# A change to a kernel

A Trainium2 kernel in raw Bass. Each change is traced through the code before it is run; then its result is given, and at the end why.

## The inputs

From the reference program:

~~~python
kernel_name = 'mk_lm_tower_d2_tok_ids2048_r4_48239a'
~~~

The reference program's inputs, by name, type and shape:

~~~text
x: int32 [8, 256]
L0_tok_Wq: float32 [4, 512, 128]
L0_tok_Wk: float32 [4, 512, 128]
L0_attn_Wr: float32 [2048, 512]
L0_attn_Wk: float32 [2048, 512]
L0_attn_Wv: float32 [2048, 512]
L0_attn_Wo: float32 [512, 2048]
L0_attn_time_decay: float32 [16, 128]
L0_attn_time_first: float32 [16, 128]
L0_attn_time_mix_k: float32 [1, 1, 512]
L0_attn_time_mix_v: float32 [1, 1, 512]
L0_attn_time_mix_r: float32 [1, 1, 512]
L0_ffn_w1: float32 [2048, 512]
L0_ffn_b1: float32 [2048]
L0_ffn_w2: float32 [512, 2048]
L0_ffn_b2: float32 [512]
L1_attn_Wq: float32 [512, 2048]
L1_attn_Wk: float32 [512, 2048]
L1_attn_Wv: float32 [512, 2048]
L1_attn_Wo: float32 [2048, 512]
L1_ffn_lut: float32 [16]
L1_ffn_gate_idx: int32 [1376, 512]
L1_ffn_up_idx: int32 [1376, 512]
L1_ffn_down_idx: int32 [512, 1376]
~~~

## The kernel

This version passes the check below. Parts that the changes do not touch are left out, as marked.

~~~python
from contextlib import ExitStack
import concourse.bass as bass
from concourse import mybir
ALU = mybir.AluOpType
ACT = mybir.ActivationFunctionType
AX = mybir.AxisListType
F32 = mybir.dt.float32
F16 = mybir.dt.float16
BF16 = mybir.dt.bfloat16
I32 = mybir.dt.int32
I16 = mybir.dt.int16
P = 128
B, S, D = 8, 256, 512
KT = D // P
NTOK = B * S
NT = NTOK // P
CH = 512
NC = NTOK // CH
TPC = CH // P
LAYERS = 4
HEADS = 16
FF = 2048
GLU = 1376
PW = 2048
EPS = 1e-5
SCALE = float(P) ** -0.5
RG = 2
R_GROUPS = HEADS // RG
F_GROUPS = FF // (4 * P)
M_GROUPS = HEADS // 4
# ... lines 31 to 36 left out
DEC = 256
GDEC_AT = 2 * (2 * G_WIDTH[0] + D_WIDTH[0])
DEC_BLOCKS = GDEC_AT // DEC
GDEC_COLS = G_COLS - GDEC_AT
# ... lines 41 to 47 stand in the diff
P_GL = [n + 2 * M_GROUPS for n in P_MO]
C_MR, C_MK, C_MV, C_DECAY, C_FIRST, C_B1, C_LUT = 0, 4, 8, 12, 28, 44, 60
N_PAR = 76
# ... lines 51 to 53 left out
def build(nc, a):
    with ExitStack() as ctx:
        def sb(name, shape, dt):
            return ctx.enter_context(nc.sbuf_tensor(name, shape, dt))
        def sem(name):
            return ctx.enter_context(nc.semaphore(name))
        h = sb("h", [P, NT, D], F32)
        planes = sb("planes", [P, 6, KT * NTOK], F16)
        wa = sb("wa", [P, 16384], F16)
        stg = sb("stg", [P, 2, PW], F32)
        ident = sb("ident", [P, P], F32)
        identb = sb("identb", [P, P], BF16)
        maskb = sb("maskb", [P, P], BF16)
# ... lines 67 to 73 stand in the diff
        rstd = sb("rstd", [P, NT], F32)
        half = sb("half", [P, TPC], F32)
        wsum = sb("wsum", [P, 8], F32)
        wsc = sb("wsc", [P, 8], F32)
        nmax = sb("nmax", [P, 4], F32)
# ... lines 79 to 81 left out
        ps = ctx.enter_context(nc.psum_tensor("ps", [P, 8, 512], F32))
# ... lines 83 to 86 left out
        def w16(at, n):
            return work[:, at:at + n // 2].bitcast(F16)
        def act_T(plane):
            return planes[:, plane, :].rearrange("p (k t) -> p k t", k=KT)
        tokT = [act_T(0), act_T(1)]
# ... lines 92 to 99 left out
        b2row = planes[:, 4, :].bitcast(F32).rearrange("p (k t) -> p k t", k=KT)[:, 0:2, (NC - 1) * CH // 2:NC * CH // 2]
        tok_tmp = [w32(2560 + i * 512, 512) for i in range(4)]
        stg_full = [sem(f"stg_full{i}") for i in range(2)]
        consts_in, rest_in, b2_in = (sem(x) for x in (
            "consts_in", "rest_in", "b2_in"))
        w_ready = sem("w_ready")
        setup_done, abs_done, wsum_ps, scale_done, b2_added = (sem(x) for x in (
            "setup_done", "abs_done", "wsum_ps", "scale_done", "b2_added"))
        dve_chain, act_chain, pool_chain, dec_chain = (sem(x) for x in (
            "dve_chain", "act_chain", "pool_chain", "dec_chain"))
# ... lines 110 to 119 left out
        ln_stat, ln_rstd, ln_x_ready, ln_T, ln_hi, ln_done = (sem(x) for x in (
            "ln_stat", "ln_rstd", "ln_x_ready", "ln_T", "ln_hi", "ln_done"))
# ... lines 122 to 125 left out
        r_sb, k_sb, kv_sb, scan_done, s_sb, o32_sb, o_hi, o_lo = (sem(x) for x in (
            "r_sb", "k_sb", "kv_sb", "scan_done", "s_sb", "o32_sb", "o_hi", "o_lo"))
        rw_hi, rw_lo, rw_out, rw_acc = (sem(x) for x in (
            "rw_hi", "rw_lo", "rw_out", "rw_acc"))
        rw_stored = [sem(f"rw_stored{i}") for i in range(2)]
        rw_in = [sem(f"rw_in{i}") for i in range(4)]
        wo_ps, wo_acc = (sem(x) for x in (
            "wo_ps", "wo_acc"))
        idx_in, dec_out = (sem(x) for x in (
            "idx_in", "dec_out"))
        gidx_in, gdec_mask, gdec_leaf, gdec_done = (sem(x) for x in (
# ... lines 137 to 145 stand in the diff
            "ga_ps", "up_ps", "silu_sb", "prod_sb", "gl_hi", "gl_lo"))
        out_sem, tick = (sem(x) for x in (
            "out_sem", "tick"))
        te, ve, se, ge = nc.tensor, nc.vector, nc.scalar, nc.gpsimd
        def wait_apart(eng, which, value):
            eng.wait_ge(which, value)
# ... lines 152 to 158 stand in the diff
            at = piece * 2 * PW
            return [slot[:, at:at + n], slot[:, at + PW:at + PW + n]]
        def pe_project(u, bank, done, w, x, between=None):
            for kt in range(KT):
                if kt == 1 and between is not None:
                    between()
                for n, (i, j) in enumerate(PASSES):
                    mm = te.matmul(ps[:, bank, :], w(i, kt), x(j, kt), start=(kt == 0 and n == 0),
                                   stop=(kt == KT - 1 and n == 2))
            mm.then_inc(done, 1)
        def pe_scores(pe, u):
            pe.wait_ge(q_split, u + 1)
            pe.wait_ge(k_split, u + 1)
            for b in range(2):
                t0 = b * S
                first = ps[:, 2, b * P:b * P + P]
                second = ps[:, 3, b * S:b * S + S]
                for n, (i, j) in enumerate(PASSES):
                    te.matmul(first, qs[i][:, t0:t0 + P], ks[j][:, t0:t0 + P], start=(n == 0), stop=False)
                te.matmul(first, identb[:, :], maskb[:, :], start=False, stop=True)
                for n, (i, j) in enumerate(PASSES):
                    te.matmul(second, qs[i][:, t0 + P:t0 + S], ks[j][:, t0:t0 + S], start=(n == 0), stop=False)
                mm = te.matmul(second[:, P:S], identb[:, :], maskb[:, :], start=False, stop=True)
            mm.then_inc(scored, 1)
# ... lines 183 to 195 left out
        def dve_q(dve, u):
            dve.wait_ge(q_hi, u + 1)
            ve.scalar_tensor_tensor(qs[1], ps[:, 0, :], SCALE, qs[0], ALU.mult, ALU.subtract).then_inc(q_split, 1)
        def dve_k(dve, u):
            dve.wait_ge(k_hi, u + 1)
            ve.tensor_tensor(ks[1], ps[:, 1, :], ks[0], ALU.subtract).then_inc(k_split, 1)
        def dve_max(dve, u):
            dve.wait_ge(scored, u + 1)
            ve.tensor_reduce(nmax[:, 0:2], ps[:, 2, 0:S].rearrange("p (b k) -> p b k", b=2), AX.X, ALU.max, negate=True)
            ve.tensor_reduce(nmax[:, 2:4], ps[:, 3, :].rearrange("p (b k) -> p b k", b=2), AX.X, ALU.max, negate=True).then_inc(row_max, 1)
# ... lines 206 to 213 left out
        def dve_norm(dve, u):
            dve.wait_ge(exps, u + 1)
            ve.reciprocal(rinv[:, :], rsum[:, :]).then_inc(inv_sum, 1)
            dve.wait_ge(inv_sum, u + 1)
            for b in range(2):
                x = prob[:, b * 384:b * 384 + P]
                ve.tensor_scalar(x, x, rinv[:, b:b + 1], None, ALU.mult)
                x = prob[:, b * 384 + P:b * 384 + 384]
                last = ve.tensor_scalar(x, x, rinv[:, 2 + b:3 + b], None, ALU.mult)
            last.then_inc(probs, 1)
# ... lines 224 to 245 left out
        def tok_out_mm(pe, u, c, last_layer):
# ... lines 247 to 249 left out
            for n, (kind, i) in enumerate(outs):
# ... lines 251 to 261 left out
                else:
# ... lines 263 to 265 left out
                    for z, (kk, at) in enumerate(terms):
                        for m, (x, y) in enumerate(PASSES):
                            mm = te.matmul(ps[:, bank, :], pT[y][:, b * 384 + at:b * 384 + at + P], encR(x, kk),
# ... lines 269 to 275 left out
        def ln_x(e):
            if 4 <= e < 16:
                return middle(*((0, 2), (0, 3), (1, 0), (1, 1))[e % 4]).rearrange("p (k t) -> p k t", k=2)
            if e < 32:
                x = planes[:, 4 + e % 4 // 2, :].bitcast(F32).rearrange("p (k t) -> p k t", k=KT)
                at = ((NC - 1) * CH if e < 16 else 0) // 2
# ... lines 282 to 288 stand in the diff
            at = kt * NTOK + CH
            return planes[:, plane, at:at + 2 * CH].bitcast(F32)
        def ln_dve_chunk(dve, f, c, chain):
            for j in range(TPC):
                ins = ve.bn_stats(stat[:, j, :], h[:, c * TPC + j, :])
            chain(ins)
            for j in range(TPC):
                ins = ve.bn_aggr(mv[:, c * TPC + j, :], stat[:, j, :])
            chain(ins)
            ve.tensor_scalar(rstd[:, c * TPC:c * TPC + TPC], mv[:, c * TPC:c * TPC + TPC, 1], EPS, None, ALU.add).then_inc(ln_stat, 1)
        def ln_pool_chunk(pool, f, c):
            pool.wait_ge(ln_stat, 4 * f + c + 1)
            r = rstd[:, c * TPC:c * TPC + TPC]
            ge.tensor_tensor(r, r, half[:, :], ALU.pow).then_inc(ln_rstd, 1)
        def ln_dve_x(dve, f, c, j):
            e = 16 * f + 4 * c + j
            tt = c * TPC + j
# ... lines 306 to 309 left out
            ve.tensor_scalar(ln_x(e), h[:, tt, :].rearrange("p (k t) -> p k t", k=2), mv[:, tt, 0:1], rstd[:, tt:tt + 1], ALU.subtract,
                             ALU.mult).then_inc(ln_x_ready, 1)
        def ln_pe(pe, f, c, j):
# ... lines 313 to 319 stand in the diff
        def ln_act(act, f, c, j):
            e = 16 * f + 4 * c + j
            tt = c * TPC + j
            act.wait_ge(ln_T, e + 1)
            src = ln_bank(e).rearrange("p (k t) -> p k t", k=KT)
            se.activation(tokT[0][:, :, tt * P:tt * P + P], src, ACT.Copy).then_inc(ln_hi, 1)
        def ln_dve_lo(dve, f, c, j):
            e = 16 * f + 4 * c + j
            tt = c * TPC + j
            dve.wait_ge(ln_hi, e + 1 - 16)
            src = ln_bank(e).rearrange("p (k t) -> p k t", k=KT)
            ve.tensor_tensor(tokT[1][:, :, tt * P:tt * P + P], src, tokT[0][:, :, tt * P:tt * P + P],
                             ALU.subtract).then_inc(ln_done, 1)
        def ln_chunk(eng, part, f, c):
            for j in range(TPC):
                part(eng, f, c, j)
        def last_pair(eng, p, pairs):
# ... lines 337 to 343 stand in the diff
                mm = te.matmul(ps[:, bank, :], x, y, start=(m == 0), stop=(m == len(pairs) - 1))
            mm.then_inc(wo_ps, 1)
        def accumulate(dve, n, bank, tt):
            dve.wait_ge(wo_ps, n + 5)
            ve.tensor_tensor(h[:, tt, :], ps[:, bank, :], h[:, tt, :], ALU.add).then_inc(wo_acc, 1)
# ... lines 349 to 386 left out
        def rw_wo(q, i, m):
            return rw_part(q, 1, i, 1)[:, m * D:m * D + D]
        def rw_uses(q):
            return RW_SLOT[:q + 1].count(RW_SLOT[q])
# ... lines 391 to 397 stand in the diff
            return nc.s_assert_within(value, 0, most, skip_runtime_bounds_check_because="the last pair skips the branch")
        class Maybe:
# ... lines 400 to 409 left out
        def rw_pe_proj(pe, c, n):
# ... lines 411 to 416 left out
            for what, done, free in ((0, r_ps, r_sb), (1, k2_ps, k_sb), (2, v_ps, kv_sb)):
                if t > 0:
                    pe.wait_ge(free, t)
                for kt in range(KT):
                    for z, (i, j) in enumerate(PASSES):
                        mm = te.matmul(ps[:, what, :], rw_w(q, what, i, kt, m), mix[what][j][:, kt, at:at + CH],
                                       start=(kt == 0 and z == 0), stop=(kt == KT - 1 and z == 2))
                mm.then_inc(done, 1)
        def rw_pe_out(pe, c, n):
            q, m, t = c * R_GROUPS + n // RG, n % RG, c * HEADS + n
            pe.wait_ge(o_lo, t + 1)
            if n == 0 and c > 0:
                pe.wait_ge(rw_acc, TPC * c)
            for j in range(TPC):
                for z, (x, y) in enumerate(PASSES):
                    mm = te.matmul(ps[:, 4 + j, :], oT[t % 4][x][:, j * P:j * P + P], rw_wo(q, y, m),
                                   start=(n == 0 and z == 0), stop=(n == HEADS - 1 and z == 2))
            mm.then_inc(rw_out, 1)
        def rw_pe(pe):
# ... lines 436 to 447 stand in the diff
            if t > 0:
                act.wait_ge(o32_sb, t)
            se.activation(r_buf, ps[:, 0, :], ACT.Sigmoid).then_inc(r_sb, 1)
            act.wait_ge(k2_ps, t + 1)
            if t > 0:
                act.wait_ge(kv_sb, t)
            se.activation(k_buf, ps[:, 1, :], ACT.Copy).then_inc(k_sb, 1)
# ... lines 455 to 468 left out
        def rw_dve(dve, c, n):
# ... lines 470 to 484 left out
            ve.scalar_tensor_tensor(o_buf.rearrange("p (b t) -> p b t", b=2), kv_buf[:, :, 1:257], par[:, C_FIRST + n:C_FIRST + n + 1],
                                    s_buf[:, :, 0:256], ALU.mult, ALU.add).then_inc(s_sb, 1)
            dve.wait_ge(s_sb, t + 1)
            dve.wait_ge(r_sb, t + 1)
            ve.tensor_tensor(o_buf, o_buf, r_buf, ALU.mult).then_inc(o32_sb, 1)
        def rw_dve_lo(dve, t):
            dve.wait_ge(o_hi, t + 1)
            ve.tensor_tensor(oT[t % 4][1], o_buf, oT[t % 4][0], ALU.subtract).then_inc(o_lo, 1)
        def rw_dve_acc(dve, c):
            dve.wait_ge(rw_out, HEADS * (c + 1))
# ... lines 495 to 504 stand in the diff
                for n in range(HEADS):
                    rw_dve(dve, c, n)
# ... lines 507 to 600 left out
        def gdec_pool_split(pool, b):
# ... lines 602 to 605 left out
            ge.tensor_scalar(hi, x, 1.0, 0.0, ALU.mult, ALU.add).then_inc(gsplit, 1)
            pool.wait_ge(gsplit, b + 1)
# ... lines 608 to 681 stand in the diff
        vT = [[planes[:, 4, (q * 2 + i) * 2048:(q * 2 + i) * 2048 + 2048].rearrange("p (t d) -> p t d", t=TPC) for i in range(2)] for q in range(2)]
        oH = [[[planes[:, 5, ((q * 4 + j) * 2 + i) * 512:((q * 4 + j) * 2 + i) * 512 + 512] for i in range(2)] for j in range(4)] for q in range(2)]
        VB, OB, FB = 7, 6, 7
        def mo_u(p, s, j):
            return p * 32 + MU + 4 * s + j
        def mo_q(pe, p, s, j, which, between=None):
            g, c = s // 4, s % 4
            slot = weight_slot("moba", g)
            u = mo_u(p, s, j)
            pe_project(u, which, k_ps if which else q_ps,
                       lambda i, kt: halves(slot, which)[i][:, kt * CH + j * P:kt * CH + j * P + P],
                       lambda i, kt: tokT[i][:, kt, c * CH:c * CH + CH], between)
# ... lines 694 to 700 stand in the diff
                pe.wait_ge(mw_acc, p * 32 + 4 * s + j)
            tt = c * TPC + j
            for kt in range(KT):
                for z, (x, y) in enumerate(PASSES):
                    mm = te.matmul(ps[:, VB, :], tokT[x][:, kt, tt * P:tt * P + P], halves(slot, 2)[y][:, kt * CH:kt * CH + CH],
                                   start=(kt == 0 and z == 0), stop=(kt == KT - 1 and z == 2))
            mm.then_inc(mv_ps, 1)
# ... lines 708 to 715 left out
        TAIL_BANK = [FB, 0, 1, 2]
# ... lines 717 to 725 left out
        def mo_pv(pe, p, s, j):
            u = mo_u(p, s, j)
            pe.wait_ge(pT_split, u + 1)
            for b in range(2):
# ... lines 730 to 732 left out
                for z, (x, y) in enumerate(PASSES):
                    mm = te.matmul(ps[:, OB, b * S + P:b * S + S], vT[s % 2][x][:, 2 * b + 1, j * P:j * P + P],
                                   pT[y][:, b * 384 + S:b * 384 + 384], start=False, stop=(z == 2))
            mm.then_inc(mo_ps, 1)
        def mo_rounds(eng, body):
            with eng.Fori(0, MO_PAIRS) as p:
                for s in range(8):
                    nstep = (p, s + 1) if s < 7 else (p + 1, 0)
                    cond = None if s < 7 else p < MO_PAIRS - 1
                    for j in range(4):
                        nround = (p, s, j + 1) if j < 3 else (*nstep, 0)
# ... lines 744 to 749 stand in the diff
                mo_v(pe, *nstep, j)
            if rcond is None:
                mo_q(pe, *nround, 1, lambda: pe_transpose_probs(pe, u))
            else:
                pe_transpose_probs(pe, u)
                with Maybe(pe, rcond):
                    mo_q(pe, *nround, 1)
            mo_pv(pe, p, s, j)
            with Maybe(pe, (p > 0) if s == 0 else None):
                if s < 7:
                    pe.wait_ge(mv_lo, p * 32 + 4 * (s + 1) + j + 1)
                else:
# ... lines 762 to 766 left out
        def mo_act_v(act, p, s, j):
            n = p * 32 + 4 * s + j
            act.wait_ge(mv_ps, n + 1)
            se.activation(vT[s % 2][0][:, j, :], ps[:, VB, :], ACT.Copy).then_inc(mv_hi, 1)
# ... lines 771 to 784 left out
        def mo_dve_v(dve, p, s, j):
            n = p * 32 + 4 * s + j
            dve.wait_ge(mv_hi, n + 1)
            ve.tensor_tensor(vT[s % 2][1][:, j, :], ps[:, VB, :], vT[s % 2][0][:, j, :], ALU.subtract).then_inc(mv_lo, 1)
        def mo_dve_acc(dve, p, s, tt, bank=FB):
# ... lines 790 to 823 left out
        def gl_pe_proj(pe, t):
# ... lines 825 to 829 left out
            for m in range(G_TILES[g]):
# ... lines 831 to 833 left out
                W = G_TILES[g] * P
# ... lines 835 to 1010 left out
        def steps8(eng, pairs, own, nxt):
            with eng.Fori(0, pairs) as p:
                for s in range(8):
                    if s < 7:
                        nxt(eng, p, s + 1)
                    else:
                        with eng.If(p < pairs - 1):
                            nxt(eng, p + 1, 0)
                    own(eng, p, s)
# ... lines 1020 to 1033 left out
        def _(sp):
# ... lines 1035 to 1049 left out
            def load_ff(i):
                sp.dma_start(stg[:, i % 2, :], a["ff_w"][i]).then_inc(stg_full[i % 2], 16)
# ... lines 1052 to 1057 left out
            for j in range(RW_PIECES):
                sp.wait_ge(rw_lo, j + 1)
                sp.dma_start(rw16[:, j, :], wa[:, j % 2 * 2 * PW:(j % 2 + 1) * 2 * PW]).then_inc(rw_stored[j % 2], 16)
                if j < RW_PIECES - 1:
                    load_rw32(j + 1)
                if j % 4 < 2 and j // 4 * 2 + j % 4 < 2 * F_GROUPS - 1:
                    i = j // 4 * 2 + j % 4
# ... lines 1065 to 1076 stand in the diff
                    sp.wait_ge(rw_out, RG * (before + 1))
                g = q % R_GROUPS
                if RW_SLOT[q] < 2:
                    at = 8192 if RW_SLOT[q] == 0 else 0
                    dst = wa[:, at:at + 8192].rearrange("p (a n) -> p a n", a=2)
                    src = rw16[:, 2 * g:2 * g + 2, :]
                else:
                    x = 2 * RW_SLOT[q] - 2
# ... lines 1085 to 1090 stand in the diff
                sp.wait_ge(dec_chain, i * DEC_OPS + 3 + 1)
                if i < DEC_BLOCKS - 1:
# ... lines 1093 to 1100 stand in the diff
            load_rw(3)
            i, q = 0, 4
            for c in range(NC):
                for n in range(HEADS):
# ... lines 1105 to 1110 left out
                        store_dec(i)
                        i += 1
                    if c == NC - 1 and n < 2:
# ... lines 1114 to 1135 stand in the diff
                    sp.dma_start(stg[:, k, :], a["mo_w"][bass.ds(q * 2 + k, 1)].rearrange("a p n -> (a p) n")).then_inc(stg_full[k], 16)
            sp.wait_ge(dec_out, 16 * DEC_BLOCKS + 16)
            at = 0
            for i in range(6):
                n = (G_WIDTH if i % 3 < 2 else D_WIDTH)[i // 3]
                if i == 5:
                    sp.wait_ge(mo_ps, MO_PAIRS * 32)
                    sp.wait_ge(mw_ps, 8 + MO_PAIRS * 32)
# ... lines 1144 to 1152 left out
        def _(pool):
            def tok_split(i):
                split(pool, i % 2, i // 2, [wa[:, 8192 + x * 4096 + i * 1024:8192 + x * 4096 + i * 1024 + 1024] for x in range(2)], i, 1024)
            def enc_low_rows(c):
                for n in range(TPC):
                    e = 8 * c + 4 + n
                    pool.wait_ge(enc_hi, e + 1)
                    ge.tensor_tensor(enc_dst(e, 1), tok_tmp[e % 4], enc_dst(e, 0), ALU.subtract).then_inc(enc_lo_rows, 1)
            tok_split(0), enc_low_rows(0), enc_low_rows(1), tok_split(1), tok_split(2)
            enc_low_rows(2), tok_split(3), rw_split_pool(pool, 0), enc_low_rows(3)
            for j in range(1, RW_PIECES):
                if j == RW_PIECES - NC:
                    ln_pool_chunk(pool, 0, 0)
                rw_split_pool(pool, j)
# ... lines 1167 to 1194 stand in the diff
                mo_w(g)
            def gl_w(g):
                for k in range(3):
# ... lines 1198 to 1208 left out
        def _(act):
            def encode(c, part):
                for e in range(8 * c + 4 * part, 8 * c + 4 * part + 4):
                    act.wait_ge(enc32, e + 1)
                    se.activation(enc_dst(e, 0), tok_tmp[e % 4], ACT.Copy).then_inc(enc_hi, 1)
# ... lines 1214 to 1217 left out
            act_exp(act, 0)
            tower(act, tok_act, encode)
            se.activation(wtmp[:, :], par[:, C_DECAY:C_DECAY + HEADS], ACT.Exp).then_inc(act_chain, 1)
# ... lines 1221 to 1246 stand in the diff
                gl_act(act, t)
                if t < NC - 1:
                    ln_chunk(act, ln_act, 3, t + 1)
        @block.vector
        def _(dve):
            k = [0]
            def chain(ins):
                k[0] += 1
                ins.then_inc(dve_chain, 1)
                dve.wait_ge(dve_chain, k[0])
# ... lines 1257 to 1263 stand in the diff
            ve.memset(mv[:, :, :], 0.0).then_inc(mw_ps, 8)
            ve.memset(rstd[:, :], 0.0).then_inc(mw_acc, 8)
# ... lines 1266 to 1307 left out
            ve.reciprocal(wsc[:, 4:6], wsc[:, 2:4]).then_inc(scale_done, 1)
            dve.wait_ge(to_free, 4 + 96 + 16)
            dve.wait_ge(rw_lo, RW_PIECES)
            dve.wait_ge(abs_done, 2 * F_GROUPS)
            ve.memset(x_buf(1)[:, :, :, 0:1], 0.0).then_inc(setup_done, 1)
            for b in range(2):
                for x in (kv_buf, s_buf):
                    ins = ve.memset(x[:, b, 0:1], 0.0)
# ... lines 1316 to 1354 stand in the diff
                    with last_pair(dve, p, MO_PAIRS):
                        dve.wait_ge(mw_acc, 8 + 52 + 4 * (s - 5))
                        ln_dve_chunk(dve, 3, s - 5, chain)
            ln_chunk(dve, ln_dve_x, 2, 0)
            ln_chunk(dve, ln_dve_lo, 2, 0)
            ln_chunk(dve, ln_dve_x, 2, 1)
            for j in range(TPC):
                mo_dve_v(dve, 0, 0, j)
            ln_chunk(dve, ln_dve_lo, 2, 1)
            ln_chunk(dve, ln_dve_x, 2, 2)
            dve_q(dve, MU)
            dve_k(dve, MU)
            ln_chunk(dve, ln_dve_lo, 2, 2)
            ln_chunk(dve, ln_dve_x, 2, 3)
            ln_chunk(dve, ln_dve_lo, 2, 3)
            dve_max(dve, MU)
            dve_norm(dve, MU)
            mo_rounds(dve, mo_dve_round)
            ln_chunk(dve, ln_dve_x, 3, 0)
            for tt in range(TPC):
                mo_dve_acc(dve, MO_PAIRS, 0, tt, TAIL_BANK[tt])
            ln_chunk(dve, ln_dve_lo, 3, 0)
# ... lines 1377 to 1401 left out
        def _(pe):
# ... lines 1403 to 1406 left out
            pe.wait_ge(abs_done, 2 * F_GROUPS)
            pe.wait_ge(to_free, 4 + 96 + 16)
# ... lines 1409 to 1441 stand in the diff
            ln_chunk(pe, ln_pe, 3, 0)
            pe.wait_ge(ln_done, 52)
            gl_pe_proj(pe, 0)
            ln_chunk(pe, ln_pe, 3, 1)
            for t in range(len(GL_T)):
                if t < len(GL_T) - 1:
                    if t + 1 < NC:
                        pe.wait_ge(ln_done, 48 + 4 * (t + 2))
# ... lines 1450 to 1453 left out
def kernel(**inputs):
# ... lines 1455 to 1458 left out
    W = {k: np.asarray(v) for k, v in inputs.items()}
# ... lines 1460 to 1483 left out
    parts, at = [], 0
# ... lines 1485 to 1490 left out
    par = flat(cols(W["L0_attn_time_mix_r"]), cols(W["L0_attn_time_mix_k"]), cols(W["L0_attn_time_mix_v"]),
               cols(W["L0_attn_time_decay"]), cols(W["L0_attn_time_first"]), cols(W["L0_ffn_b1"]),
               np.broadcast_to(W["L1_ffn_lut"], (P, 16)))
# ... lines 1494 to 1501 left out
        np.eye(P, dtype=f), np.where(i[None, :] > i[:, None], f(-1e30), f(0)),
        (i[:, None] + P * np.arange(KT)[None, :]).astype(f),
        np.broadcast_to(np.arange(D, dtype=f), (P, D)), flat(rows(enc.T, S)), flat(rows(enc, D))], axis=1)
# ... lines 1505 to 1517 left out
~~~

## The check

Each version is built for the chip and then run in the instruction-level simulator with its race detector on. The run must end, and the outputs must be finite and agree with the reference within bounds. A version can fail by a data race, a semaphore race, a deadlock, NaN or inf, wrong values, a read of memory that it has not written, or a refusal by the build. The simulator fills memory that was never written with NaN and refuses most reads of bytes that still belong to an earlier tile.

## Change 1, to the kernel above

~~~diff
--- before.py
+++ after.py
@@ -41,7 +41,7 @@
 GDEC_BLOCKS = GDEC_COLS // DEC
 RW_PIECES = 2 * R_GROUPS
 RW_UNITS = NC * R_GROUPS
-RW_SLOT = [q % 4 for q in range(RW_UNITS - 4)] + [0, 2, 3, 0]
+RW_SLOT = [(0, 3, 1, 2)[q % 4] for q in range(RW_UNITS - R_GROUPS)] + [(0, 3, 2)[q % 3] for q in range(R_GROUPS)]
 P_RW = LAYERS // 2
 P_FF = [P_RW + RW_PIECES, LAYERS // 2 + 2 * F_GROUPS]
 P_MO = [n + F_GROUPS for n in P_FF]
@@ -67,7 +67,6 @@
         par = sb("par", [P, N_PAR], F32)
         wdec = sb("wdec", [P, HEADS], F32)
         wtmp = sb("wtmp", [P, HEADS], F32)
-        cur = sb("cur", [P, 2, 8], F32)
         lutx = sb("lutx", [P, 8], I32)
         stat = sb("stat", [P, TPC, 6], F32)
         mv = sb("mv", [P, NT, 2], F32)
@@ -137,9 +136,8 @@
             "gidx_in", "gdec_mask", "gdec_leaf", "gdec_done"))
         gsplit, gfree = (sem(x) for x in (
             "gsplit", "gfree"))
-        par_cur = sem("par_cur")
-        h_ps, g32, g_hi, g_lo = (sem(x) for x in (
-            "h_ps", "g32", "g_hi", "g_lo"))
+        h_ps, g32, g_hi, g_lo, ff_out, ff_acc = (sem(x) for x in (
+            "h_ps", "g32", "g_hi", "g_lo", "ff_out", "ff_acc"))
         mv_ps, mv_hi, mv_lo, mo_ps, mo_hi, mo_lo, mw_ps, mw_acc = (sem(x) for x in (
             "mv_ps", "mv_hi", "mv_lo", "mo_ps", "mo_hi", "mo_lo", "mw_ps", "mw_acc"))
         ga_ps, up_ps, silu_sb, prod_sb, gl_hi, gl_lo = (sem(x) for x in (
@@ -152,7 +150,7 @@
             eng.sem_inc(tick, 1)
         def weight_slot(stage, g):
             if stage == "ffn":
-                return wa[:, (g % 2) * 4096:(g % 2) * 4096 + 4096]
+                return wa[:, g * 4096:g * 4096 + 4096]
             b_slot = planes[:, 2:4, :].rearrange("p a b -> p (a b)")
             return b_slot if g % 2 == 0 else wa[:, :]
         def halves(slot, piece, n=PW):
@@ -282,7 +280,7 @@
                 return x[:, 2 * (e % 2):2 * (e % 2) + 2, at:at + CH // 2]
             return w32(5382 + e % 4 * 512, 512).rearrange("p (k t) -> p k t", k=2)
         def ln_bank(e):
-            if 4 <= e < 28:
+            if 4 <= e < 44:
                 return ps[:, 3, :]
             return ps[:, (6 if e < 4 else 4) + e % 2, :]
         def middle(plane, kt):
@@ -313,7 +311,7 @@
             e = 16 * f + 4 * c + j
             pe.wait_ge(ln_x_ready, e + 1)
             if e >= 2:
-                pe.wait_ge(ln_done, e if 4 <= e < 28 else e - 1)
+                pe.wait_ge(ln_done, e if 4 <= e < 44 else e - 1)
             for kt in range(KT):
                 mm = te.transpose(ln_bank(e)[:, kt * P:kt * P + P], ln_x(e)[:, kt // 2, kt % 2 * P:kt % 2 * P + P], ident[:, :])
             mm.then_inc(ln_T, 1)
@@ -337,7 +335,7 @@
             return eng.If(p > pairs - 2)
         def first_pair(eng, p):
             return eng.If(p < 1)
-        O_FF, O_GL = 0, 4 * NC * F_GROUPS
+        O_GL = 0
         def out_tile(pe, n, bank, pairs):
             pe.wait_ge(wo_acc, n + 1)
             for m, (x, y) in enumerate(pairs):
@@ -391,7 +389,7 @@
         WR_FF = LAYERS
         WR_MO = WR_FF + 2 * F_GROUPS
         WR_GL = WR_MO + 4 * M_GROUPS
-        FF_PAIRS, MO_PAIRS = F_GROUPS // 2, M_GROUPS // 2
+        MO_PAIRS = M_GROUPS // 2
         def at_most(value, most):
             if isinstance(value, int):
                 return value
@@ -436,12 +434,12 @@
             for c in range(NC):
                 for n in range(HEADS):
                     rw_pe_proj(pe, c, n)
+                    if c > 0 or n >= 2:
+                        rw_pe_out(pe, *divmod(c * HEADS + n - 2, HEADS))
                     if c < NC - 1 and 4 <= n < 4 + TPC:
                         ln_pe(pe, 0, c + 1, n - 4)
                     if c == NC - 1 and n >= 4:
                         ln_pe(pe, 1, (n - 4) // TPC, (n - 4) % TPC)
-                    if c > 0 or n >= 2:
-                        rw_pe_out(pe, *divmod(c * HEADS + n - 2, HEADS))
         def rw_act(act, c, n):
             t = c * HEADS + n
             act.wait_ge(r_ps, t + 1)
@@ -495,10 +493,10 @@
             for j in range(TPC):
                 x = h[:, c * TPC + j, :]
                 ve.tensor_tensor(x, ps[:, 4 + j, :], x, ALU.add).then_inc(rw_acc, 1)
-        RW_DEC = [(0, 1, 4, 5, 6, 7, 12, 13, 14, 15), (0, 3, 4, 5, 6, 7, 12, 13, 14, 15),
-                  (0, 3, 4, 5, 6, 7, 12, 13, 14, 15), (0, 1, 4, 6, 7, 9, 10, 12, 13, 15)]
-        FF_DEC = 8
-        assert sum(map(len, RW_DEC)) + FF_DEC == DEC_BLOCKS
+        RW_DEC = [(0, 1, 3, 4, 5, 6, 7, 12, 13, 14, 15), (0, 1, 3, 4, 5, 6, 7, 12, 13, 14, 15),
+                  (0, 1, 3, 4, 5, 6, 7, 12, 13, 14, 15), (0, 1, 3, 4, 6, 7, 8, 10, 11, 13, 14)]
+        FF_DEC = (3, 7, 11, 15)
+        assert sum(map(len, RW_DEC)) + len(FF_DEC) == DEC_BLOCKS
         def rw_dve_all(dve, chain):
             i = 0
             for c in range(NC):
@@ -608,74 +606,142 @@
             ge.tensor_tensor(lo, x, hi, ALU.subtract).then_inc(gfree, 1)
         def split(pool, k, before, dst, nth, n=PW):
             wait_apart(pool, stg_full[k], 16 + before * 16)
-            ge.tensor_scalar(dst[0], stg[:, k, 0:n], 1.0, 0.0, ALU.mult, ALU.add).then_inc(pool_chain, 1)
+            for x in range(0, n, CH):
+                ins = ge.tensor_scalar(dst[0][:, x:x + CH], stg[:, k, x:x + CH], 1.0, 0.0, ALU.mult, ALU.add)
+            ins.then_inc(pool_chain, 1)
             pool.wait_ge(pool_chain, nth + 1)
-            ge.tensor_tensor(dst[1], stg[:, k, 0:n], dst[0], ALU.subtract).then_inc(w_ready, 1)
+            for x in range(0, n, CH):
+                ins = ge.tensor_tensor(dst[1][:, x:x + CH], stg[:, k, x:x + CH], dst[0][:, x:x + CH], ALU.subtract)
+            ins.then_inc(w_ready, 1)
         f32_buf = [w32(i * 512, 512) for i in range(2)]
-        def ff_g(q, m, i):
-            if q == 0:
-                return w16(1024 + (m * 2 + i) * 256, 512)
-            at = (m * 2 + i) // 3 * NTOK + (1 + (m * 2 + i) % 3) * CH
-            return planes[:, 5, at:at + CH]
-        gT = [[[ff_g(q, m, i) for i in range(2)] for m in range(4)] for q in range(2)]
+        NF = NC * HEADS
+        FF_LAG, FF_BUF = 4, 6
+        gT = [[w16(1024 + (n * 2 + i) * 256, 512) for i in range(2)] for n in range(FF_BUF)]
         magic = 1.5 * 2.0 ** 23
-        def ff_pe_proj(pe, p, s):
-            g, c = s // 4, s % 4
+        def ff_pe_proj(pe, t):
+            c, k = t // HEADS, t % HEADS
+            g, m = k // 4, k % 4
             slot = weight_slot("ffn", g)
+            if c == 0 and m == 0:
+                pe.wait_ge(w_ready, WR_FF + 2 * g + 1)
+            if k == 0:
+                pe.wait_ge(ln_done, 16 + 4 * (c + 1))
+            if t < 3:
+                pe.wait_ge((r_sb, k_sb, kv_sb)[t], NC * HEADS)
+            else:
+                pe.wait_ge(g32, t - 2)
+            for kt in range(KT):
+                at = kt * CH + m * P
+                for x in range(2):
+                    mm = te.matmul(ps[:, t % 3, :], slot[:, at:at + P], tokT[x][:, kt, c * CH:c * CH + CH],
+                                   start=(kt == 0 and x == 0), stop=(kt == KT - 1 and x == 1))
+            mm.then_inc(h_ps, 1)
+        def ff_pe_out(pe, t):
+            c, k = t // HEADS, t % HEADS
+            g, m = k // 4, k % 4
+            slot = weight_slot("ffn", g)
+            if c == 0 and m == 0:
+                pe.wait_ge(w_ready, WR_FF + 2 * g + 2)
+            if t == 0:
+                pe.wait_ge(rw_acc, TPC * NC)
+            elif k == 0:
+                pe.wait_ge(ff_acc, TPC * c)
+            pe.wait_ge(g_lo, t + 1)
+            for j in range(TPC):
+                for x in range(2):
+                    mm = te.matmul(ps[:, 4 + j, :], gT[t % FF_BUF][x][:, j * P:j * P + P], slot[:, PW + m * D:PW + m * D + D],
+                                   start=(k == 0 and x == 0), stop=(k == HEADS - 1 and x == 1))
+            mm.then_inc(ff_out, 1)
+        def ff_act(act, t):
+            act.wait_ge(h_ps, t + 1)
+            if t == 0:
+                act.wait_ge(o_lo, NC * HEADS)
+            elif t > 1:
+                act.wait_ge(g_lo, t - 1)
+            se.activation(f32_buf[t % 2], ps[:, t % 3, :], ACT.Gelu, bias=par[:, C_B1 + t % HEADS:C_B1 + t % HEADS + 1]).then_inc(g32, 1)
+            act.wait_ge(g32, t + 1)
+            if t >= FF_BUF:
+                act.wait_ge(ff_out, t - FF_BUF + 1)
+            se.activation(gT[t % FF_BUF][0], f32_buf[t % 2], ACT.Copy).then_inc(g_hi, 1)
+        def ff_dve(dve, t):
+            dve.wait_ge(g_hi, t + 1)
+            ve.tensor_tensor(gT[t % FF_BUF][1], f32_buf[t % 2], gT[t % FF_BUF][0], ALU.subtract).then_inc(g_lo, 1)
+        def ff_dve_acc(dve, c):
+            dve.wait_ge(ff_out, HEADS * (c + 1))
+            for j in range(TPC):
+                x = h[:, c * TPC + j, :]
+                ve.tensor_tensor(x, ps[:, 4 + j, :], x, ALU.add).then_inc(ff_acc, 1)
+        def ff_dve_b2(dve, tt):
+            if tt == 0:
+                dve.wait_ge(b2_in, 16)
+            x = h[:, tt, :].rearrange("p (k t) -> p k t", k=2)
+            ve.tensor_tensor(x, x, b2row, ALU.add).then_inc(b2_added, 1)
+        def ff_ln(t):
+            c, k = t // HEADS, t % HEADS
             if c == 0:
-                pe.wait_ge(w_ready, p * 4 + WR_FF + 2 * g + 2)
-            for m in range(4):
-                n = p * 32 + 4 * s + m
-                if not (isinstance(p, int) and s == 0):
-                    pe.wait_ge(g32, n - 3)
-                for kt in range(KT):
-                    at = kt * CH + m * P
-                    for x in range(2):
-                        mm = te.matmul(ps[:, m, :], slot[:, at:at + P], tokT[x][:, kt, c * CH:c * CH + CH],
-                                       start=(kt == 0 and x == 0), stop=(kt == KT - 1 and x == 1))
-                mm.then_inc(h_ps, 1)
-        def ff_pe_out(pe, p, s):
-            slot = weight_slot("ffn", s // 4)
-            pe.wait_ge(g_lo, p * 32 + 4 * s + 4)
-            for j in range(TPC):
-                out_tile(pe, O_FF + p * 32 + 4 * s + j, 6 + j % 2,
-                         [(gT[s % 2][m][x][:, j * P:j * P + P], slot[:, PW + m * D:PW + m * D + D]) for m in range(4) for x in range(2)])
-        def ff_act(act, p, s):
-            g = s // 4
-            if s % 4 == 0:
-                act.wait_ge(par_cur, p * 2 + g + 1)
-            for m in range(4):
-                n = p * 32 + 4 * s + m
-                first = isinstance(p, int) and s == 0
-                act.wait_ge(h_ps, n + 1)
-                if not (first and m < 2):
-                    act.wait_ge(g_lo, n - 1)
-                se.activation(f32_buf[m % 2], ps[:, m, :], ACT.Gelu, bias=cur[:, g, m:m + 1]).then_inc(g32, 1)
-                act.wait_ge(g32, n + 1)
-                if m == 0 and not (isinstance(p, int) and s < 1):
-                    act.wait_ge(wo_ps, O_FF + p * 32 + 4 * s)
-                se.activation(gT[s % 2][m][0], f32_buf[m % 2], ACT.Copy).then_inc(g_hi, 1)
-        def ff_dve(dve, p, s):
-            g = s // 4
-            if s % 4 == 0:
-                if not (isinstance(p, int) and g == 0):
-                    dve.wait_ge(g_hi, p * 32 + 4 * s)
-                ve.tensor_copy(cur[:, g, 0:4], par[:, bass.ds(at_most(p * 8 + 4 * g, 12) + C_B1, 4)]).then_inc(par_cur, 1)
-            for m in range(4):
-                n = p * 32 + 4 * s + m
-                dve.wait_ge(g_hi, n + 1)
-                ve.tensor_tensor(gT[s % 2][m][1], f32_buf[m % 2], gT[s % 2][m][0], ALU.subtract).then_inc(g_lo, 1)
-        def ff_dve_acc(dve, p, s):
-            for j in range(TPC):
-                accumulate(dve, O_FF + p * 32 + 4 * s + j, 6 + j % 2, (s % 4) * TPC + j)
+                return (1, NC - 1, k // 2 - 4) if k in (8, 10, 12, 14) else None
+            return (2, c - 1, k // 2 - 4) if k in (8, 10, 12, 14) else None
+        def ff_pe(pe):
+            for t in range(NF):
+                ff_pe_proj(pe, t)
+                if t < 2:
+                    rw_pe_out(pe, NC - 1, HEADS - 2 + t)
+                if t >= FF_LAG:
+                    ff_pe_out(pe, t - FF_LAG)
+                if ff_ln(t):
+                    ln_pe(pe, *ff_ln(t))
+            ff_pe_out(pe, NF - FF_LAG)
+            pe.wait_ge(g32, NF)
+            pe.wait_ge(w_ready, WR_MO + 4)
+            mo_q(pe, 0, 0, 0, 0)
+            mo_q(pe, 0, 0, 0, 1)
+            for t in range(NF - FF_LAG + 1, NF):
+                ff_pe_out(pe, t)
+        def ff_act_all(act):
+            for t in range(NF):
+                ff_act(act, t)
+                if ff_ln(t):
+                    ln_act(act, *ff_ln(t))
+        def ff_dve_all(dve, chain):
+            i = DEC_BLOCKS - len(FF_DEC)
+            for t in range(NF):
+                c, k = t // HEADS, t % HEADS
+                ff_dve(dve, t)
+                if t == 1:
+                    rw_dve_acc(dve, NC - 1)
+                if c > 0 and k == FF_LAG - 1:
+                    ff_dve_acc(dve, c - 1)
+                if k == 4:
+                    f, x = (1, NC - 1) if c == 0 else (2, c - 1)
+                    if c == 0:
+                        dve.wait_ge(rw_acc, TPC * NC)
+                    else:
+                        dve.wait_ge(ff_acc, TPC * c)
+                    ln_dve_chunk(dve, f, x, chain)
+                if k == 6:
+                    ln_chunk(dve, ln_dve_x, 1 if c == 0 else 2, NC - 1 if c == 0 else c - 1)
+                if ff_ln(t):
+                    ln_dve_lo(dve, *ff_ln(t))
+                if c == 0 and t in FF_DEC:
+                    dec_block(dve, i)
+                    i += 1
+                if k in (9, 11, 13, 15):
+                    ff_dve_b2(dve, c * TPC + k // 2 - 4)
         def ternary(pool, k, before, which, dst, nth):
             x = stg[:, k, :]
             pool.wait_ge(stg_full[k], 16 + before * 16)
-            ge.tensor_scalar(x, x, wsc[:, 4 + which:5 + which], magic, ALU.mult, ALU.add).then_inc(pool_chain, 1)
+            parts = [slice(at, at + CH) for at in range(0, PW, CH)]
+            for q in parts:
+                ins = ge.tensor_scalar(x[:, q], x[:, q], wsc[:, 4 + which:5 + which], magic, ALU.mult, ALU.add)
+            ins.then_inc(pool_chain, 1)
             pool.wait_ge(pool_chain, nth * 2 + PC_FF + 1)
-            ge.tensor_scalar(x, x, -magic, 1.0, ALU.add, ALU.mult).then_inc(pool_chain, 1)
+            for q in parts:
+                ins = ge.tensor_scalar(x[:, q], x[:, q], -magic, 1.0, ALU.add, ALU.mult)
+            ins.then_inc(pool_chain, 1)
             pool.wait_ge(pool_chain, nth * 2 + PC_FF + 2)
-            ge.tensor_scalar(dst, x, 1.0, -1.0, ALU.min, ALU.max).then_inc(w_ready, 1)
+            for q in parts:
+                ins = ge.tensor_scalar(dst[:, q], x[:, q], 1.0, -1.0, ALU.min, ALU.max)
+            ins.then_inc(w_ready, 1)
         PC_FF = WR_FF
         PC_MO = PC_FF + 4 * F_GROUPS
         MU = LAYERS * NC
@@ -694,7 +760,7 @@
         def mo_v(pe, p, s, j):
             g, c = s // 4, s % 4
             slot = weight_slot("moba", g)
-            if c == 0 and j == 0:
+            if c == 0 and j == 0 and not (isinstance(p, int) and s == 0):
                 pe.wait_ge(w_ready, p * 8 + WR_MO + 4 * g + 4)
             pe.wait_ge(mv_lo, p * 32 + 4 * s + j)
             if not (isinstance(p, int) and s == 0):
@@ -744,6 +810,8 @@
                         body(p, s, j, nround, nstep, cond if j == 3 else None, cond)
         def mo_pe(pe, p, s, j, nround, nstep, rcond, scond):
             u = mo_u(p, s, j)
+            if s == 2 and j == 0:
+                pe.wait_ge(ln_done, 48)
             with Maybe(pe, rcond):
                 mo_q(pe, *nround, 0)
             with Maybe(pe, scond):
@@ -1065,12 +1133,14 @@
                     sp.wait_ge(abs_done, i + 1)
                     load_abs(i + 1)
             def load_rw(q):
-                if q == 0:
+                if q < 2:
                     sp.wait_ge(k_ps, MU)
-                elif q == 1:
+                    sp.wait_ge(rw_stored[0], 16 + 16 * (q + 1))
+                    sp.wait_ge(rw_stored[1], 16 + 16 * (q + 1))
+                elif q == 2:
                     for k in range(2):
                         sp.wait_ge(rw_stored[k], 16 + 16 * (RW_PIECES // 2))
-                elif q < 4:
+                elif q == 3:
                     sp.wait_ge(to_free, 4 + 96 + 16)
                 else:
                     before = max(x for x in range(q) if RW_SLOT[x] == RW_SLOT[q])
@@ -1085,6 +1155,7 @@
                     dst = planes[:, x:x + 2, :].rearrange("p a (k t) -> p (a k) t", k=KT)[:, :, CH:3 * CH]
                     src = rw16[:, 2 * g:2 * g + 2, :].rearrange("p a (k t) -> p (a k) t", k=KT)
                 sp.dma_start(dst, src).then_inc(rw_in[RW_SLOT[q]], 16)
+            load_rw(0), load_rw(1)
             def load_idx(i):
                 sp.dma_start(dec_idx, a["glu_idx"][:, i * DEC:i * DEC + DEC]).then_inc(idx_in, 16)
             def store_dec(i):
@@ -1093,8 +1164,7 @@
                     load_idx(i + 1)
                 sp.wait_ge(dec_chain, (i + 1) * DEC_OPS + 1)
                 sp.dma_start(dec_dram[:, i * DEC:i * DEC + DEC], dec_v[:, 0, :]).then_inc(dec_out, 16)
-            for q in range(3):
-                load_rw(q)
+            load_rw(2)
             sp.wait_ge(mix_lo, 12)
             sp.wait_ge(wsum_ps, 1)
             load_idx(0)
@@ -1114,22 +1184,18 @@
                         if n == 0:
                             sp.wait_ge(mix_lo, 12 * NC)
                         load_ff(n)
-                    if c == NC - 1 and n in (8, 10):
-                        sp.wait_ge(w_ready, WR_FF + n // 2 - 3)
-                        load_ff(n // 2 - 2)
+                    if c == NC - 1 and n in (4, 6, 8, 10):
+                        sp.wait_ge(w_ready, WR_FF + n // 2 - 1)
+                        load_ff(n // 2)
             assert q == RW_UNITS
             sp.wait_ge(rw_out, HEADS * NC)
             sp.dma_start(b2row, a["b2"].rearrange("p (k t) -> p k t", k=2)).then_inc(b2_in, 16)
-            for k in range(4, 8):
-                sp.wait_ge(w_ready, WR_FF + k - 1)
-                load_ff(k)
-                for x in range(2 if k < 6 else 0):
-                    store_dec(i)
-                    i += 1
-                if k == 5:
-                    while i < DEC_BLOCKS:
-                        store_dec(i)
-                        i += 1
+            sp.wait_ge(w_ready, WR_FF + 5)
+            load_ff(6)
+            store_dec(i), store_dec(i + 1)
+            sp.wait_ge(w_ready, WR_FF + 6)
+            load_ff(7)
+            store_dec(i + 2), store_dec(i + 3)
             with sp.Fori(0, 2 * M_GROUPS) as q:
                 for k in range(2):
                     wait_apart(sp, w_ready, q * 2 + WR_MO + k - 1)
@@ -1167,28 +1233,31 @@
             def ffn_piece(g, k):
                 dst = weight_slot("ffn", g)[:, k * PW:k * PW + PW]
                 ternary(pool, k, P_FF[k] + g, k, dst, 2 * g + k)
-            for c in range(NC):
-                for n in range(HEADS):
-                    if c < NC - 1 and n == 2:
-                        ln_pool_chunk(pool, 0, c + 1)
-                    if c == NC - 1 and n in (2, 5, 9):
-                        ln_pool_chunk(pool, 1, (2, 5, 9).index(n))
-                    if c == NC - 1 and n in (6, 8, 10, 12):
-                        if n == 6:
-                            last = max(q for q in range(RW_UNITS) if RW_SLOT[q] == 1)
-                            pool.wait_ge(scale_done, 1)
-                            pool.wait_ge(rw_out, RG * (last + 1))
-                        ffn_piece((n - 6) // 4, (n - 6) // 2 % 2)
+            def slot_free(slot):
+                last = max(q for q in range(RW_UNITS) if RW_SLOT[q] == slot)
+                pool.wait_ge(rw_out, RG * (last + 1))
+            for c in range(1, NC):
+                ln_pool_chunk(pool, 0, c)
+            pool.wait_ge(scale_done, 1)
+            slot_free(1)
+            ffn_piece(0, 0)
+            ln_pool_chunk(pool, 1, 0)
+            ffn_piece(0, 1)
+            ln_pool_chunk(pool, 1, 1)
+            ffn_piece(1, 0), ffn_piece(1, 1)
+            ln_pool_chunk(pool, 1, 2)
+            slot_free(0)
+            ffn_piece(2, 0)
+            ln_pool_chunk(pool, 1, 3)
+            ffn_piece(2, 1), ffn_piece(3, 0), ffn_piece(3, 1)
             def mo_w(g):
                 for k in range(4):
                     split(pool, k % 2, P_MO[k % 2] + 2 * g + k // 2, halves(weight_slot("moba", g), k), PC_MO + 4 * g + k)
-            ln_pool_chunk(pool, 1, NC - 1)
-            for g in range(2, F_GROUPS):
-                pool.wait_ge(wo_ps, O_FF + 4 + 16 * (g - 1))
-                ffn_piece(g, 0), ffn_piece(g, 1)
+            pool.wait_ge(rw_out, HEADS * NC)
             mo_w(0)
             for c in range(NC):
                 ln_pool_chunk(pool, 2, c)
+            pool.wait_ge(ff_out, NF)
             mo_w(1)
             for g in (2, 3):
                 pool.wait_ge(mw_ps, 8 + 16 * (g - 1))
@@ -1221,26 +1290,15 @@
             act.wait_ge(act_chain, 1)
             se.activation(wdec[:, :], wtmp[:, :], ACT.Exp, scale=-1.0).then_inc(act_chain, 1)
             rw_act_all(act)
-            ff_act(act, 0, 0)
-            with act.Fori(0, FF_PAIRS) as p:
-                for s in range(8):
-                    if s < 7:
-                        ff_act(act, p, s + 1)
-                        if s == 1:
-                            with first_pair(act, p):
-                                ln_chunk(act, ln_act, 1, 3)
-                    else:
-                        with act.If(p < FF_PAIRS - 1):
-                            ff_act(act, p + 1, 0)
-            ln_chunk(act, ln_act, 2, 0)
-            for j in range(TPC):
-                mo_act_v(act, 0, 0, j)
-            ln_chunk(act, ln_act, 2, 1)
+            ff_act_all(act)
+            act.wait_ge(g_lo, NF)
             act_q(act, MU)
             act_k(act, MU)
-            ln_chunk(act, ln_act, 2, 2)
-            ln_chunk(act, ln_act, 2, 3)
+            mo_act_v(act, 0, 0, 0)
             act_exp(act, MU)
+            for j in range(1, TPC):
+                mo_act_v(act, 0, 0, j)
+            ln_chunk(act, ln_act, 2, NC - 1)
             mo_rounds(act, lambda *x: mo_act(act, *x))
             ln_chunk(act, ln_act, 3, 0)
             for t in range(len(GL_T)):
@@ -1257,7 +1315,7 @@
             ve.memset(ones, 1.0).then_inc(to_free, 4)
             ve.memset(wsum[:, :], 0.0).then_inc(wo_ps, 4)
             ve.memset(half[:, :], -0.5).then_inc(wo_acc, 2)
-            ve.memset(cur[:, :, :], 0.0).then_inc(rw_stored[0], 16)
+            ve.memset(nmax[:, :], 0.0).then_inc(rw_stored[0], 16)
             ve.memset(wsc[:, :], 0.0).then_inc(rw_stored[1], 16)
             ve.memset(rsum[:, :], 0.0).then_inc(dec_out, 16)
             ve.memset(stat[:, :, :], 0.0).then_inc(dec_chain, 1)
@@ -1316,39 +1374,19 @@
             dve.wait_ge(act_chain, 2)
             rw_dve_all(dve, chain)
             rw_dve_lo(dve, HEADS * NC - 1)
-            dve.wait_ge(o_lo, HEADS * NC)
-            ff_dve(dve, 0, 0)
-            rw_dve_acc(dve, NC - 1)
-            dve.wait_ge(rw_acc, TPC * NC)
-            ln_dve_chunk(dve, 1, NC - 1, chain)
-            with dve.Fori(0, FF_PAIRS) as p:
-                for s in range(8):
-                    if s < 7:
-                        ff_dve(dve, p, s + 1)
-                        if s == 0:
-                            with first_pair(dve, p):
-                                ln_chunk(dve, ln_dve_x, 1, 3)
-                        if s == 1:
-                            with first_pair(dve, p):
-                                ln_chunk(dve, ln_dve_lo, 1, 3)
-                    else:
-                        with dve.If(p < FF_PAIRS - 1):
-                            ff_dve(dve, p + 1, 0)
-                    ff_dve_acc(dve, p, s)
-                    with first_pair(dve, p):
-                        dec_block(dve, DEC_BLOCKS - FF_DEC + s)
-                    if s >= 4:
-                        with first_pair(dve, p):
-                            dve.wait_ge(b2_in, 16)
-                            dve.wait_ge(wo_acc, 2 + O_FF + 4 * (s + 1))
-                            for tt in range((s - 4) * TPC, (s - 3) * TPC):
-                                x = h[:, tt, :].rearrange("p (k t) -> p k t", k=2)
-                                ins = ve.tensor_tensor(x, x, b2row, ALU.add)
-                            ins.then_inc(b2_added, 1)
-                            dve.wait_ge(b2_added, s - 3)
-                        with last_pair(dve, p, FF_PAIRS):
-                            dve.wait_ge(wo_acc, 2 + O_GL - 12 + 4 * (s - 4))
-                            ln_dve_chunk(dve, 2, s - 4, chain)
+            ff_dve_all(dve, chain)
+            dve_q(dve, MU)
+            dve_k(dve, MU)
+            ff_dve_acc(dve, NC - 1)
+            mo_dve_v(dve, 0, 0, 0)
+            dve_max(dve, MU)
+            dve.wait_ge(ff_acc, TPC * NC)
+            ln_dve_chunk(dve, 2, NC - 1, chain)
+            dve_norm(dve, MU)
+            for j in range(1, TPC):
+                mo_dve_v(dve, 0, 0, j)
+            ln_chunk(dve, ln_dve_x, 2, NC - 1)
+            ln_chunk(dve, ln_dve_lo, 2, NC - 1)
             def mo_dve_round(p, s, j, *rest):
                 mo_dve(dve, p, s, j, *rest)
                 if s >= 5 and j == 3:
@@ -1409,33 +1447,13 @@
             te.matmul(ps[:, 7, 0:8], ones, wsum[:, :], start=True, stop=True).then_inc(wsum_ps, 1)
             pe.wait_ge(scale_done, 1)
             rw_pe(pe)
-            pe.wait_ge(r_sb, NC * HEADS)
-            pe.wait_ge(k_sb, NC * HEADS)
-            pe.wait_ge(kv_sb, NC * HEADS)
-            pe.wait_ge(ln_done, 28)
-            ff_pe_proj(pe, 0, 0)
-            rw_pe_out(pe, NC - 1, HEADS - 2), rw_pe_out(pe, NC - 1, HEADS - 1)
-            pe.wait_ge(rw_acc, TPC * NC)
-            def ff_pe_next(pe, p, s):
-                if s == 3:
-                    with first_pair(pe, p):
-                        pe.wait_ge(ln_done, 32)
-                ff_pe_proj(pe, p, s)
-                if s == 2:
-                    with first_pair(pe, p):
-                        ln_chunk(pe, ln_pe, 1, 3)
-            steps8(pe, FF_PAIRS, ff_pe_out, ff_pe_next)
-            ln_chunk(pe, ln_pe, 2, 0)
-            pe.wait_ge(ln_done, 36)
-            for j in range(TPC):
+            ff_pe(pe)
+            pe.wait_ge(ff_acc, TPC * NC)
+            mo_v(pe, 0, 0, 0)
+            pe_scores(pe, MU)
+            for j in range(1, TPC):
                 mo_v(pe, 0, 0, j)
-            ln_chunk(pe, ln_pe, 2, 1)
-            mo_q(pe, 0, 0, 0, 0)
-            mo_q(pe, 0, 0, 0, 1)
-            ln_chunk(pe, ln_pe, 2, 2)
-            ln_chunk(pe, ln_pe, 2, 3)
-            pe.wait_ge(ln_done, 48)
-            pe_scores(pe, MU)
+            ln_chunk(pe, ln_pe, 2, NC - 1)
             mo_rounds(pe, lambda *x: mo_pe(pe, *x))
             for tt in range(TPC):
                 mo_out_tail(pe, tt, weight_slot("moba", 1))
~~~

### Trace

1. Hunks in order.
- `RW_SLOT`: new slot order, three slots for the last eight units.
- `cur` and `par_cur` go; `ff_out`, `ff_acc` arrive.
- `weight_slot("ffn")`: four slots of 4096 columns, all of `wa`.
- `ln_bank` and `ln_pe`: bank 3 through e = 43.
- `rw_pe`: `rw_pe_out` moves before `ln_pe`.
- `RW_DEC`/`FF_DEC`: new decode positions.
- `split`/`ternary`: parts of 512 columns.
- FFN: 64 steps, banks 0 to 2 for projections and 4 to 7 for output, six `gT` buffers.
- `mo_v`: first `w_ready` wait dropped; `mo_pe` waits `ln_done` 48 only at s = 2.
- SP: earlier `load_rw`, new `load_ff` points.
- Pool: new order. ACT, DVE, PE: FFN tail interleaved with the first moba unit.

2. Slots. `RW_UNITS` is 32. Units 0 to 23 cycle 0, 3, 1, 2; units 24 to 31 use 0, 3, 2, 0, 3, 2, 0, 3. Slot 1 is last used by unit 22 and slot 0 by unit 30. Does `ffn_piece(0, 0)` overwrite live weights? `slot_free(1)` waits `rw_out` 46 and `slot_free(0)` waits 62, exactly those units. Closed for `wa`.

3. Early `load_rw`. Unit 0 waits `k_ps` 16 and `rw_stored` 32 each, pieces 0 and 1; unit 1 waits 48, pieces 2 and 3. The base 16 comes from the memsets, `nmax` replacing `cur`. Slot 1 (unit 2) waits for all stores, needed since `wa[0:8192]` stages them. Slot 3 now lacks `to_free`; whether planes 4 and 5 are read after `k_ps` 16 depends on encoder placements that are left out.

4. Decode counts: 4 × 11 + 4 = 48, against the old 40 + 8 = 48. The body issuing loads and stores in the SP loop is left out.

5. FFN weight staging. `load_ff(i)` must follow piece i-2, that is `w_ready` WR_FF + i - 1. n = 4 gives +1 for i = 2; n = 10 gives +4 for i = 5; the tail gives +5 for 6 and +6 for 7. Piece 5 needs `ln_pool_chunk(1, 3)`, fed by DVE at t = 4. SP meanwhile stores the blocks of t = 3 and 7, whose projections use groups 0 and 1, already ready. Is there a cycle at g = 3? Its first half uses load 6, issued before those stores; its second half is wanted only by output 12 at t = 16. No cycle.

6. FFN banks. t = 0, 1, 2 wait `r_sb`, `k_sb`, `kv_sb` at 64. t = 3 reuses bank 0 with `g32` 1; t = 63 reuses bank 0 with `g32` 61, covering t = 60. Banks 4 to 7: `ff_pe_out(0)` waits `rw_acc` 16, and k = 0 of chunk c waits `ff_acc` 4c. DVE accumulates chunk 0 at t = 19 while PE issues output 16 at t = 20. Output 15 is issued at PE t = 19, and DVE at t = 19 waits `ff_out` 16. No hang.

7. `gT`: t ≥ 6 waits `ff_out` t - 5, so step t - 6 has been read. `f32_buf[t % 2]` waits `g_lo` t - 1, so t - 2 is done. First use waits `o_lo` 64. Bias columns are `C_B1 + t % 16`, sixteen columns.

8. `ff_dve_b2` increments `b2_added` with no DVE wait. Can its h write meet `ff_dve_acc` unordered? The last addition of chunk 0 is at t = 15, the accumulation at t = 19. `ff_dve(19)` waits `g_hi` 20, ACT step 19 waits `g_lo` 18, and that comes from DVE step 17, issued after the addition; VectorE is strict FIFO in the Trainium skill's ScalarE/VectorE queue statement. The chain closes it.

9. LN during FFN. f = 2 chunk 0 is transposed at t = 24 to 30, when all reads of `tokT` chunk 0 are earlier on PE. Bank 3 uses `ln_done` e for e = 4 to 43, so each previous reader is finished. The last in-loop call, e = 43, waits 43, enough for `mo_q` on chunk 0 (36). Scores write bank 3 after `ff_acc` 16, whose DVE instructions follow the low part of e = 43. Closed.

10. First moba weights: `mo_w(0)` fills planes 2 and 3 after `rw_out` 64; PE waits `w_ready` WR_MO + 4 before `mo_q`, which covers the removed wait in `mo_v`. `mo_w(1)` waits `ff_out` 64 before `wa`. `ACT` begins `act_q` while outputs 61 to 63 may read `gT`; the placement of `qs` is left out.

11. Tail of LN f = 2. PE now runs `pe_scores(pe, MU)`, `mo_v` 1 to 3, then `ln_chunk(pe, ln_pe, 2, NC - 1)` for e = 44 to 47, in banks 4, 5, 4, 5. e = 47 waits `ln_done` 46, so the DVE reads for 46 (bank 4) and 47 (bank 5) remain outstanding. The removed `pe.wait_ge(ln_done, 48)` stood before scores; its replacement is `if s == 2 and j == 0`.

12. What does PE write before that wait? At s = 0, j = 0: `mo_q(0, 0, 1, 0)` in bank 0, `mo_v(0, 1, 0)` in bank 7 after `mv_lo` 4, then `mo_q(…, 1, lambda: pe_transpose_probs(pe, u))`. `mv_lo` 4 comes from `mo_dve_v` j = 3, issued before `ln_dve_x`/`ln_dve_lo` of chunk 3. The probabilities come from `dve_norm(dve, MU)`, earlier still. Neither orders PE behind the final LN reads.

13. Which banks hold the transposes? The body is left out. q and k occupy 0 and 1, scores 2 and 3, `OB` is 6, `VB` and `FB` 7. Six 128-column blocks need two fp32 banks, leaving 4 and 5. Hence a transpose of unit 16 can write bank 4 or 5 while `ln_dve_lo` of e = 46 or 47 still reads `ln_bank(e)`. The Trainium skill's PSUM page names TensorE write with VectorE read on one bank and quadrant as a collision that hardware does not arbitrate. A wait on `probs` does not close it.

14. Data side of the same move: chunk 3 tokens are first used by `mo_v`/`mo_q` for s = 3, issued inside s = 2, after the wait. That part is ordered, so the new wait covers tokens but not banks.

15. Weighing: queue counts and weight slots hold. The strongest finding is the unordered reuse of banks 4 and 5 at the first moba round, conditional on the left-out transposer; `qs` over `gT` and slot 3 are weaker unknowns of the same kind. The forecast is a data race.

Verdict before the run: it fails with a data race (chance of passing: 35 in 100).

### Result

The version failed with a data race.

~~~text
RaceCondition: Single-core race (core 0)
READ(h) without proper synchronization with prior op WRITE(h) which is DVE instruction #1885, but this READ is only synchronized with DVE instructions through #1884.
Prior Instruction I-6892 : DVE TensorTensor out=[dt.float32@h_set+7680:[[8192, 128], [1, 512]]] in=[dt.float32@h_set+7680:[[8192, 128], [1, 512]], dt.float32@planes_set+17152:[[24576, 128], [1024, 2], [1, 256]]] op=AluOpType.add  update:S[b2_added]++1
Current Instruction I-6901 : DVE TensorTensor out=[dt.float32@h_set+7680:[[8192, 128], [1, 512]]] in=[dt.float32@ps_set+3584:[[4096, 128], [1, 512]], dt.float32@h_set+7680:[[8192, 128], [1, 512]]] op=AluOpType.add  update:S[ff_acc]++1
~~~

## Trying a fix

The message concerns two VectorE instructions on `h_set+7680`, tile 7680 / 512 = 15. I-6892, `DVE instruction #1885`, is `ff_dve_b2(dve, 15)` at t = 63. I-6901 is j = 3 of `ff_dve_acc(dve, NC - 1)`, reading bank 7 (`ps_set+3584`). Its `ff_out` 64 rests on `g_lo` 64 from `ff_dve(dve, 63)`, issued just before the addition, hence order only through #1884. Step 8's chain works for chunks 0 to 2 because later FFN steps follow their additions; chunk 3 has none. The change dropped the `b2_added` wait. A repair must wait for 4(c + 1) additions; `ff_dve_acc` serves every chunk. A second dropped order is step 13's: PE needs `ln_done` 48 before round 0, since the transposes there likely use banks 4 and 5.

~~~diff
--- before.py
+++ after.py
@@ -669,4 +669,5 @@
         def ff_dve_acc(dve, c):
             dve.wait_ge(ff_out, HEADS * (c + 1))
+            dve.wait_ge(b2_added, TPC * (c + 1))
             for j in range(TPC):
                 x = h[:, c * TPC + j, :]
@@ -1455,4 +1456,5 @@
                 mo_v(pe, 0, 0, j)
             ln_chunk(pe, ln_pe, 2, NC - 1)
+            pe.wait_ge(ln_done, 48)
             mo_rounds(pe, lambda *x: mo_pe(pe, *x))
             for tt in range(TPC):
~~~

At chunk c exactly 4(c + 1) additions are already issued, so the `b2_added` wait is reachable and orders tile 15. The `ln_done` wait follows the last PE transpose; VectorE and ScalarE both finish chunk 3 before their own `mo_rounds`, so no cycle arises. What stays open is what the first fault may have hidden in left-out lines: where `qs` lies relative to `gT`, and other moba bank or buffer reuse. These keep the odds moderate. Chance of passing: 66 in 100.

The patched version failed with a data race.

~~~text
RaceCondition: Single-core race (core 0)
READ(planes) without proper synchronization with prior op WRITE(planes) which is DVE instruction #1924, but this READ is only synchronized with DVE instructions through #1919.
Prior Instruction I-6963 : DVE TensorTensor wait:S[ln_hi]>=17 out=[dt.float16@planes_set+8192:[[49152, 128], [2048, 4], [1, 128]]] in=[dt.float32@ps_set+1536:[[4096, 128], [1, 512]], dt.float16@planes_set:[[49152, 128], [2048, 4], [1, 128]]] op=AluOpType.subtract  update:S[ln_done]++1
Current Instruction I-14831 :  PE Matmult out=[dt.float32@ps_set:[[4096, 128], [1, 512]]] in=[dt.float16@planes_set+8192:[[49152, 128], [1, 512]], dt.float16@planes_set+16512:[[49152, 128], [1, 128]]] start_tensor_calc=False stop_tensor_calc=False tile_size=(128, 128) tile_position=(0, 0) 
~~~

### A second try, on top of the first

The first fault is gone: the run now reaches the moba rounds, where a second fault that it hid shows. I-6963 (`ln_hi` >= 17, bank 3, `planes_set+8192`) is `ln_dve_lo` of e = 32, already run at t = 24. From `DVE instruction #1885` the code gives 2 for q and k, 4 accumulations, 1 v, 2 maxima, 9 statistics, 5 for `dve_norm`, 3 v, 4 x and 4 low parts: #1919. Then 4 x and #1924, a second e = 32. The change added the new tail, but left the old block from `ln_chunk(dve, ln_dve_x, 2, 0)` to the second `dve_norm(dve, MU)`. I-14831 is `mo_q(0, 0, 1, 0)`, reading `tokT[1]` while the copy rewrites it. The stale block must go; waits would keep its surplus increments.

~~~diff
--- before.py
+++ after.py
@@ -1395,18 +1395,4 @@
                         dve.wait_ge(mw_acc, 8 + 52 + 4 * (s - 5))
                         ln_dve_chunk(dve, 3, s - 5, chain)
-            ln_chunk(dve, ln_dve_x, 2, 0)
-            ln_chunk(dve, ln_dve_lo, 2, 0)
-            ln_chunk(dve, ln_dve_x, 2, 1)
-            for j in range(TPC):
-                mo_dve_v(dve, 0, 0, j)
-            ln_chunk(dve, ln_dve_lo, 2, 1)
-            ln_chunk(dve, ln_dve_x, 2, 2)
-            dve_q(dve, MU)
-            dve_k(dve, MU)
-            ln_chunk(dve, ln_dve_lo, 2, 2)
-            ln_chunk(dve, ln_dve_x, 2, 3)
-            ln_chunk(dve, ln_dve_lo, 2, 3)
-            dve_max(dve, MU)
-            dve_norm(dve, MU)
             mo_rounds(dve, mo_dve_round)
             ln_chunk(dve, ln_dve_x, 3, 0)
~~~

VectorE then performs the first moba unit and LN f = 2 once, as PE and ACT do, so `ln_done` is 48, `mv_lo` 4 and `q_split`, `k_split` one per unit when the rounds begin. The new tail already holds every step of the deleted block; chunks 0 to 2 ran inside the FFN. The rounds, the later weight staging and the GLU stage with `O_GL` = 0 are not yet exercised, and left-out lines there are the remaining risk. Chance of passing: 76 in 100.

The patched version passed the check.

The pass shows that deleting the stale block removes the second race. The first try's run had already got past the tile 15 race. The first is cured by a wait, the second by removing the repeated work; the patched version was not run on a chip. `pe.wait_ge(ln_done, 48)` before `mo_rounds` rests on a guess at left-out lines and was never tested alone. It holds PE back from round 0 until the last low parts are done, and makes the wait at `s == 2` redundant.

## Why change 1 failed

VectorE program order alone does not order a read after a write: with no explicit drain between them, the read needs a wait whose count proves that write. This is in the first message and on the Trainium skill's VectorE page. Before the change `dve.wait_ge(b2_added, s - 3)` supplied it. The page also measures that one intervening DVE op removes the stale read; five intervene here, so that measurement gives no stale read to expect on a chip, and no chip run was made.

The second rule: steps moved into a new tail must leave their old place.

The trace in hindsight. The forecast of a data race was right, but it did not rest on a reported cause: steps 11 to 13 decided it through banks 4 and 5, whereas the first message names h tile 15.

Step 8: "The chain closes it" holds for chunk 0, and likewise for chunks 1 and 2, but not for chunk 3.

Step 13 rests on the left-out transposer. Both runs of the patches had the added `ln_done` wait, so none shows whether that hazard is real.

The trace also missed the old DVE block left before `mo_rounds`, which repeats the `ln_dve_x` and `ln_dve_lo` steps of LN f = 2 and the first moba unit's DVE work. It raises their semaphores a second time, so step 15's "queue counts and weight slots hold" is false for the counts. The second message shows the block's effect.

The doubts on slot 3 and `qs` brought no failure: the patched version passes with both unchanged.

To carry over. When a DVE update of a tile is interleaved with a pipelined loop, test the last chunk after the loop as well: find a wait whose count proves that update complete, since a semaphore from the DVE instruction before it does not. When a change moves steps to a new place, check on every engine that the old place no longer holds them.
